# Sixth one-hot table, two double-bank Gram buffers, reordered table products, and the output layer deferred by one tile

A Trainium2 kernel in raw Bass, reviewed for correctness before it was run.

## The reference

~~~python
import numpy as np
import jax
import jax.numpy as jnp
def _softmax(x, axis=-1):
    return jax.nn.softmax(x, axis=axis)
def _gelu(x):
    return jax.nn.gelu(x, approximate=True)
def _silu(x):
    return jax.nn.silu(x)
def _sigmoid(x):
    return jax.nn.sigmoid(x)
def _layernorm(x, axis=-1, eps=1e-05):
    m = jnp.mean(x, axis=axis, keepdims=True)
    v = jnp.var(x, axis=axis, keepdims=True)
    return (x - m) / jnp.sqrt(v + eps)
def _scatter_add(tgt, idx, src, axis=0):
    return tgt.at[idx].add(src)
def _segment_sum(src, seg, n):
    return jax.ops.segment_sum(src, seg, n)
kernel_name = 'mk_dlrm_tower_d1_rec_r8_2349a2'
def setup_inputs(seed: int=0):
    np.random.seed(seed)
    _w = jnp.asarray
    def _rec_inputs():
        import jax
        import jax.numpy as jnp
        _tk = jax.random.key(seed)
        ids = jnp.stack([jax.random.randint(jax.random.fold_in(_tk, 200 + f), (512,), 0, v, jnp.int32) for f, v in enumerate([125000, 12500, 1250, 1250, 12500, 1000, 1000, 1000, 1250, 12500, 12500, 1250, 12500, 12500, 1250, 12500, 1000, 1250, 12500, 1000, 1250, 1250, 1250, 1250, 1000, 1250])], axis=1)
        tbl_0 = 0.05 * jax.random.normal(jax.random.fold_in(_tk, 500 + 0), (125000, 128), jnp.float32)
        tbl_1 = 0.05 * jax.random.normal(jax.random.fold_in(_tk, 500 + 1), (12500, 128), jnp.float32)
        tbl_2 = 0.05 * jax.random.normal(jax.random.fold_in(_tk, 500 + 2), (1250, 128), jnp.float32)
        tbl_3 = 0.05 * jax.random.normal(jax.random.fold_in(_tk, 500 + 3), (1250, 128), jnp.float32)
        tbl_4 = 0.05 * jax.random.normal(jax.random.fold_in(_tk, 500 + 4), (12500, 128), jnp.float32)
        tbl_5 = 0.05 * jax.random.normal(jax.random.fold_in(_tk, 500 + 5), (1000, 128), jnp.float32)
        tbl_6 = 0.05 * jax.random.normal(jax.random.fold_in(_tk, 500 + 6), (1000, 128), jnp.float32)
        tbl_7 = 0.05 * jax.random.normal(jax.random.fold_in(_tk, 500 + 7), (1000, 128), jnp.float32)
        tbl_8 = 0.05 * jax.random.normal(jax.random.fold_in(_tk, 500 + 8), (1250, 128), jnp.float32)
        tbl_9 = 0.05 * jax.random.normal(jax.random.fold_in(_tk, 500 + 9), (12500, 128), jnp.float32)
        tbl_10 = 0.05 * jax.random.normal(jax.random.fold_in(_tk, 500 + 10), (12500, 128), jnp.float32)
        tbl_11 = 0.05 * jax.random.normal(jax.random.fold_in(_tk, 500 + 11), (1250, 128), jnp.float32)
        tbl_12 = 0.05 * jax.random.normal(jax.random.fold_in(_tk, 500 + 12), (12500, 128), jnp.float32)
        tbl_13 = 0.05 * jax.random.normal(jax.random.fold_in(_tk, 500 + 13), (12500, 128), jnp.float32)
        tbl_14 = 0.05 * jax.random.normal(jax.random.fold_in(_tk, 500 + 14), (1250, 128), jnp.float32)
        tbl_15 = 0.05 * jax.random.normal(jax.random.fold_in(_tk, 500 + 15), (12500, 128), jnp.float32)
        tbl_16 = 0.05 * jax.random.normal(jax.random.fold_in(_tk, 500 + 16), (1000, 128), jnp.float32)
        tbl_17 = 0.05 * jax.random.normal(jax.random.fold_in(_tk, 500 + 17), (1250, 128), jnp.float32)
        tbl_18 = 0.05 * jax.random.normal(jax.random.fold_in(_tk, 500 + 18), (12500, 128), jnp.float32)
        tbl_19 = 0.05 * jax.random.normal(jax.random.fold_in(_tk, 500 + 19), (1000, 128), jnp.float32)
        tbl_20 = 0.05 * jax.random.normal(jax.random.fold_in(_tk, 500 + 20), (1250, 128), jnp.float32)
        tbl_21 = 0.05 * jax.random.normal(jax.random.fold_in(_tk, 500 + 21), (1250, 128), jnp.float32)
        tbl_22 = 0.05 * jax.random.normal(jax.random.fold_in(_tk, 500 + 22), (1250, 128), jnp.float32)
        tbl_23 = 0.05 * jax.random.normal(jax.random.fold_in(_tk, 500 + 23), (1250, 128), jnp.float32)
        tbl_24 = 0.05 * jax.random.normal(jax.random.fold_in(_tk, 500 + 24), (1000, 128), jnp.float32)
        tbl_25 = 0.05 * jax.random.normal(jax.random.fold_in(_tk, 500 + 25), (1250, 128), jnp.float32)
        _rk = jax.random.fold_in(_tk, 7)
        r_dense_features = -0.000520686 + 1.00062 * jax.random.normal(jax.random.fold_in(_rk, 101), (512, 128), jnp.float32)
        W_top1 = 0.0405887 * jax.random.normal(jax.random.fold_in(_tk, 801), (607, 512), jnp.float32)
        W_top2 = 0.0441942 * jax.random.normal(jax.random.fold_in(_tk, 802), (512, 256), jnp.float32)
        W_top3 = 0.0625 * jax.random.normal(jax.random.fold_in(_tk, 803), (256, 1), jnp.float32)
        b_top1 = jnp.zeros((512,), jnp.float32)
        b_top2 = jnp.zeros((256,), jnp.float32)
        return (r_dense_features, ids, tbl_0, tbl_1, tbl_2, tbl_3, tbl_4, tbl_5, tbl_6, tbl_7, tbl_8, tbl_9, tbl_10, tbl_11, tbl_12, tbl_13, tbl_14, tbl_15, tbl_16, tbl_17, tbl_18, tbl_19, tbl_20, tbl_21, tbl_22, tbl_23, tbl_24, tbl_25, W_top1, b_top1, W_top2, b_top2, W_top3)
    r_dense_features, ids, tbl_0, tbl_1, tbl_2, tbl_3, tbl_4, tbl_5, tbl_6, tbl_7, tbl_8, tbl_9, tbl_10, tbl_11, tbl_12, tbl_13, tbl_14, tbl_15, tbl_16, tbl_17, tbl_18, tbl_19, tbl_20, tbl_21, tbl_22, tbl_23, tbl_24, tbl_25, W_top1, b_top1, W_top2, b_top2, W_top3 = _rec_inputs()
    def _L0_rec_setup():
        import jax, jax.numpy as jnp
        import numpy as np
        B, F, D = (2048, 26, 128)
        key = jax.random.key(seed)
        k1, k2 = jax.random.split(key)
        dense_features = jax.random.normal(k1, (B, D), dtype=jnp.float32)
        sparse_values = jax.random.normal(k2, (B, F, D), dtype=jnp.float32)
        return {'dense_features': dense_features, 'sparse_values': sparse_values}
    _L0_rec_all = _L0_rec_setup()
    _L0_rec_in = {k: v for k, v in _L0_rec_all.items() if k in ()}
    del _L0_rec_all
    return {'r_dense_features': r_dense_features, 'ids': ids, 'tbl_0': tbl_0, 'tbl_1': tbl_1, 'tbl_2': tbl_2, 'tbl_3': tbl_3, 'tbl_4': tbl_4, 'tbl_5': tbl_5, 'tbl_6': tbl_6, 'tbl_7': tbl_7, 'tbl_8': tbl_8, 'tbl_9': tbl_9, 'tbl_10': tbl_10, 'tbl_11': tbl_11, 'tbl_12': tbl_12, 'tbl_13': tbl_13, 'tbl_14': tbl_14, 'tbl_15': tbl_15, 'tbl_16': tbl_16, 'tbl_17': tbl_17, 'tbl_18': tbl_18, 'tbl_19': tbl_19, 'tbl_20': tbl_20, 'tbl_21': tbl_21, 'tbl_22': tbl_22, 'tbl_23': tbl_23, 'tbl_24': tbl_24, 'tbl_25': tbl_25, 'W_top1': W_top1, 'b_top1': b_top1, 'W_top2': W_top2, 'b_top2': b_top2, 'W_top3': W_top3}
def reference(r_dense_features, ids, tbl_0, tbl_1, tbl_2, tbl_3, tbl_4, tbl_5, tbl_6, tbl_7, tbl_8, tbl_9, tbl_10, tbl_11, tbl_12, tbl_13, tbl_14, tbl_15, tbl_16, tbl_17, tbl_18, tbl_19, tbl_20, tbl_21, tbl_22, tbl_23, tbl_24, tbl_25, W_top1, b_top1, W_top2, b_top2, W_top3):
    import jax
    import jax.numpy as jnp
    def _L0_rec_ref(dense_features, sparse_values):
        import jax, jax.numpy as jnp
        import numpy as np
        B, F, D = (2048, 26, 128)
        sd = jnp.einsum('bfd,bd->bf', sparse_values, dense_features)
        ss = jnp.einsum('bfd,bgd->bfg', sparse_values, sparse_values)
        iu, ju = jnp.triu_indices(F, k=1)
        pairs = ss[:, iu, ju]
        return jnp.concatenate([dense_features, sd, pairs], axis=1)
    e = jnp.stack([tbl_0[ids[:, 0]], tbl_1[ids[:, 1]], tbl_2[ids[:, 2]], tbl_3[ids[:, 3]], tbl_4[ids[:, 4]], tbl_5[ids[:, 5]], tbl_6[ids[:, 6]], tbl_7[ids[:, 7]], tbl_8[ids[:, 8]], tbl_9[ids[:, 9]], tbl_10[ids[:, 10]], tbl_11[ids[:, 11]], tbl_12[ids[:, 12]], tbl_13[ids[:, 13]], tbl_14[ids[:, 14]], tbl_15[ids[:, 15]], tbl_16[ids[:, 16]], tbl_17[ids[:, 17]], tbl_18[ids[:, 18]], tbl_19[ids[:, 19]], tbl_20[ids[:, 20]], tbl_21[ids[:, 21]], tbl_22[ids[:, 22]], tbl_23[ids[:, 23]], tbl_24[ids[:, 24]], tbl_25[ids[:, 25]]], axis=1)
    z = _L0_rec_ref(r_dense_features, e)
    z = z.reshape(z.shape[0], -1)
    h = jnp.concatenate([z, r_dense_features], axis=1)
    h = jnp.maximum(h @ W_top1 + b_top1, 0.0)
    h = jnp.maximum(h @ W_top2 + b_top2, 0.0)
    y = h @ W_top3
    return y
_drawn_inputs = setup_inputs
def setup_inputs(seed=0):
    import zlib
    import numpy as np
    out = dict(_drawn_inputs(seed))
    spreads = {'b_top1': (0.0, 0.1), 'b_top2': (0.0, 0.1)}
    factors = {}
    for name, (base, spread) in spreads.items():
        noise = np.random.default_rng([zlib.crc32(name.encode()), seed]).standard_normal(out[name].shape)
        drawn = base * np.exp(spread * noise) if base else spread * noise
        out[name] = jnp.asarray(drawn.astype(out[name].dtype))
    for name, factor in factors.items():
        out[name] = (out[name] * factor).astype(out[name].dtype)
    return out
~~~

## The kernel before

This version passed the check below.

~~~python
from contextlib import ExitStack
import concourse.bass as bass
from concourse import mybir
F32 = mybir.dt.float32
F32R = mybir.dt.float32r
I32 = mybir.dt.int32
ALU = mybir.AluOpType
ACT = mybir.ActivationFunctionType
P = 128
BATCH, D, FIELDS = 512, 128, 26
H1, H2 = 512, 256
TILES = BATCH // P
SLOTS = FIELDS + 1
PITCH = 32
QUADS = P // PITCH
FIRST_B = 3
STEPS = (SLOTS - FIRST_B) // QUADS
assert STEPS * QUADS == SLOTS - FIRST_B
COPIES = 2
OC1, OC2 = H1 // P, H2 // P
HOT_ROWS = 1000
HOT = [5, 6, 7, 16, 19]
NHOT = len(HOT)
KT = 8
KP = HOT_ROWS // KT
KP_A = KP // 16 * 16
KS_ACT = [[4, 5, 6], [4, 5], [4, 5], [4, 5], [4, 5], [4, 5]]
RUNS_DVE = [[(0, 2), (2, 4), (7, 8)],
            [(0, 2), (2, 4), (6, 8)],
            [(0, 2), (2, 4), (6, 8)],
            [(0, 2), (2, 4), (6, 8)],
            [(0, 2), (2, 4), (6, 8)],
            [(0, 2), (2, 4), (6, 8)]]
RING = 3
TABLE_RING = 4
EARLY = 1 + NHOT
SLOT_TABLES = HOT + [f for f in range(FIELDS) if f not in HOT]
COLD = SLOT_TABLES[NHOT:]
BATCHES, _slot = [], EARLY
for _n in [len(COLD) - 18, 4, 4, 4, 4, 2]:
    BATCHES.append((_slot, _n))
    _slot += _n
assert _slot == SLOTS
NB = len(BATCHES)
NB_DVE, NB_ACT = len(BATCHES[0::2]), len(BATCHES[1::2])
assert NB <= 2 * (NHOT - 2)
COLS = QUADS * FIELDS
PARTS = 8
BANKS = 1
BUFS = 4 // BANKS
PER_BANK = P // QUADS // PARTS // BANKS
BANK = 512
FOLD_DVE, FOLD_ACT = [0, 1], [2, 3]
def build(nc, ins, out):
    with ExitStack() as ctx:
        def sb(name, shape, dt=F32):
            return ctx.enter_context(nc.sbuf_tensor(name, shape, dt))
        def ps(name, shape):
            return ctx.enter_context(nc.psum_tensor(name, shape, F32))
        def sem(name):
            return ctx.enter_context(nc.semaphore(name))
        ids = sb("ids_sb", [P, TILES, FIELDS], I32)
        dense = sb("dense", [P, TILES, D])
        ident = sb("ident", [P, P])
        rows = sb("rows", [P, len(COLD), D])
        early = sb("early", [P, EARLY, BATCH])
        vecs = sb("vecs", [P, P, PITCH])
        dots = sb("dots", [P, STEPS, P])
        w1_dense = sb("w1_dense", [P, 2, H1])
        w1_fold = sb("w1_fold", [P, H1])
        w1_dots = sb("w1_dots", [P, STEPS, H1])
        w2 = sb("w2", [P, OC1, H2])
        w3 = sb("w3", [P, OC2])
        b1 = sb("b1", [P, OC1])
        b2 = sb("b2", [P, OC2])
        h1 = sb("h1", [P, OC1, P])
        h2 = sb("h2", [P, OC2, P])
        y = sb("y", [P, TILES])
        hot_ids = sb("hot_ids", [NHOT, BATCH], I32)
        hot_ids_r = sb("hot_ids_r", [NHOT, BATCH], F32R)
        ones_row = sb("ones_row", [NHOT, NHOT, P])
        ones_row_r = sb("ones_row_r", [NHOT, NHOT, P], F32R)
        table = sb("table", [P, TABLE_RING, KT, D])
        table_hi = sb("table_hi", [P, NHOT, KT, D], F32R)
        table_lo = sb("table_lo", [P, NHOT, KT, D], F32R)
        row_id = sb("row_id", [P, KT])
        minus_row_id = sb("minus_row_id", [P, KT])
        distance = sb("distance", [P, 3, BATCH])
        one_hot = sb("one_hot", [P, RING, KT, BATCH], F32R)
        ps_dve = ps("ps_dve", [P, 4, P])
        ps_act = ps("ps_act", [P, 4, P])
        ps_gram = ps("ps_gram", [P, BUFS * BANKS, BANK])
        ps_h_bank = ps("ps_h_bank", [P, 2, BANK])
        ps_h_dve = ps_h_bank[:, 0, 0:H1 // 2].rearrange("h (o p) -> h o p", p=P)
        ps_h_act = ps_h_bank[:, 1, 0:H1 // 2].rearrange("h (o p) -> h o p", p=P)
        ps_h2_dve, ps_h2_act = ps_gram[:, 0, 0:P], ps_gram[:, 1, 0:P]
        ps_y = ps_gram[:, 2, 0:1]
        ps_pick = ps_gram[:, 2:4, :]
        ps_ids = ps_gram[:, 0:2, :]
        s_ids = sem("s_ids")
        s_dense = sem("s_dense")
        s_hot_ids = sem("s_hot_ids")
        s_table = [sem(f"s_table{i}") for i in range(NHOT)]
        s_w1 = sem("s_w1")
        s_w2 = sem("s_w2")
        s_zero = sem("s_zero")
        s_ident = sem("s_ident")
        s_row_id = sem("s_row_id")
        s_minus = sem("s_minus")
        s_pad = sem("s_pad")
        s_w1_fold = sem("s_w1_fold")
        s_ones = sem("s_ones")
        s_ones_row = sem("s_ones_row")
        s_ones_row_r = sem("s_ones_row_r")
        s_hot_ids_r = sem("s_hot_ids_r")
        s_ps_ids = sem("s_ps_ids")
        s_distance = sem("s_distance")
        s_hi = sem("s_hi")
        s_lo = sem("s_lo")
        s_hot_dve = sem("s_hot_dve")
        s_hot_act = sem("s_hot_act")
        s_picked = sem("s_picked")
        s_pick_read = sem("s_pick_read")
        s_rows = [sem(f"s_rows{g}") for g in range(NB)]
        s_dense_tp = sem("s_dense_tp")
        s_tp = sem("s_tp")
        s_dve_read = sem("s_dve_read")
        s_act_read = sem("s_act_read")
        s_early = sem("s_early")
        s_gram = sem("s_gram")
        s_spare_dve = sem("s_spare_dve")
        s_spare_act = sem("s_spare_act")
        s_fold_dve = sem("s_fold_dve")
        s_fold_act = sem("s_fold_act")
        s_h1_dve = sem("s_h1_dve")
        s_h1_act = sem("s_h1_act")
        s_h2 = sem("s_h2")
        s_y = sem("s_y")
        s_h_dve_read = sem("s_h_dve_read")
        s_h_act_read = sem("s_h_act_read")
        s_h2_dve_read = sem("s_h2_dve_read")
        s_h2_act_read = sem("s_h2_act_read")
        s_y_read = sem("s_y_read")
        s_out = sem("s_out")
        DENSE_READ = 1
        def wait_reuse(eng, s, count):
            if not (isinstance(count, int) and count <= 0):
                eng.wait_ge(s, count)
        def steps_made(steps, i, n=0):
            return sum(len(x) for x in steps[:i]) + n
        def slots_block(g):
            s0, n = BATCHES[g]
            return vecs[:, :, s0:s0 + n].rearrange("d p f -> d f p")
        def fold_blocks(samples, part, quads=(), spare=False):
            src = ps_gram[:, part % BUFS * BANKS:(part % BUFS + 1) * BANKS, 0:PER_BANK * COLS].rearrange(
                "a k (g s c) -> a k g s c", g=PER_BANK, s=QUADS)
            dst = dots[:, :, :].rearrange("a j (h k g s) -> a h s k g j", h=PARTS, k=BANKS, g=PER_BANK)
            for s in samples:
                if spare:
                    yield dst[0:PITCH, part, s], src[PITCH * s:PITCH * (s + 1), :, :, s, 0:STEPS]
                for q in () if spare else quads:
                    rows = PITCH if q > 0 else SLOTS
                    yield (dst[PITCH * q:PITCH * q + rows, part, s],
                           src[PITCH * s:PITCH * s + rows, :, :, s, FIRST_B - 1 + q:FIELDS:QUADS])
        block = ctx.enter_context(nc.Block())
        @block.sync
        def _(sp):
            def load_table(i):
                whole = ins[f"tbl_{HOT[i]}"].rearrange("(p k) d -> p k d", k=KT)
                if i >= TABLE_RING:
                    sp.wait_ge(s_lo, i - TABLE_RING + 1)
                sp.dma_start(table[0:KP_A, i % TABLE_RING], whole[0:KP_A]).then_inc(s_table[i], 16)
                sp.dma_start(table[KP_A:KP, i % TABLE_RING], whole[KP_A:KP]).then_inc(s_table[i], 16)
            sp.dma_start(ids[:, :, :], ins["ids"].rearrange("(p t) f -> p t f", t=TILES)).then_inc(s_ids, 16)
            sp.dma_start(hot_ids[:, :], ins["hot_ids"]).then_inc(s_hot_ids, 16)
            load_table(0)
            sp.dma_start(dense[:, :, :], ins["r_dense_features"].rearrange("(p t) d -> p t d", t=TILES)
                         ).then_inc(s_dense, 16)
            load_table(1)
            for i in range(2, NHOT):
                sp.wait_ge(s_hi, i - 1)
                load_table(i)
            sp.wait_ge(s_hi, NHOT - 1)
            sp.dma_start(w1_dense[:, :, :], ins["w1_dense"]).then_inc(s_w1, 16)
            sp.dma_start(w1_dots[:, :, :], ins["w1_dots"]).then_inc(s_w1, 16)
            sp.dma_start(b1[:, :], ins["b_top1"]).then_inc(s_w1, 16)
            sp.dma_start(w2[:, :, :], ins["W_top2"]).then_inc(s_w2, 16)
            sp.dma_start(b2[:, :], ins["b_top2"]).then_inc(s_w2, 16)
            sp.dma_start(w3[:, :], ins["W_top3"]).then_inc(s_w2, 16)
            sp.wait_ge(s_y_read, TILES)
            sp.dma_start(out.rearrange("(p t) o -> p (t o)", t=TILES), y[:, :]).then_inc(s_out, 16)
            sp.wait_ge(s_out, 16)
        @block.gpsimd
        def _(pool):
            nc.gpsimd.memset(ones_row[:, :, :], 1.0).then_inc(s_ones, 1)
            pool.wait_ge(s_ones, 1)
            nc.gpsimd.affine_select(out=ones_row[:, :, :], in_=ones_row[:, :, :], compare_op=ALU.is_equal, fill=0.0,
                                    base=0, pattern=[[-1, NHOT], [0, P]], channel_multiplier=1
                                    ).then_inc(s_ones_row, 1)
            nc.gpsimd.memset(ident[:, :], 0.0).then_inc(s_zero, 1)
            nc.gpsimd.iota(row_id[:, :], [[1, KT]], base=0, channel_multiplier=KT,
                           allow_small_or_imprecise_dtypes=True).then_inc(s_row_id, 1)
            pool.wait_ge(s_zero, 1)
            nc.gpsimd.affine_select(out=ident[:, :], in_=ident[:, :], compare_op=ALU.not_equal, fill=1.0,
                                    base=0, pattern=[[-1, P]], channel_multiplier=1).then_inc(s_ident, 1)
            pool.wait_ge(s_ids, 16)
            for t in range(TILES):
                for g, (s0, n) in enumerate(BATCHES):
                    if t >= 1:
                        pool.wait_ge(s_tp, (t - 1) * NB + g + 1)
                    for slot in range(s0, s0 + n):
                        f = SLOT_TABLES[slot - 1]
                        pool.indirect_dma_start(
                            out=rows[:, slot - EARLY, :], out_offset=None, in_=ins[f"tbl_{f}"],
                            in_offset=bass.IndirectOffsetOnAxis(ap=ids[:, t, f:f + 1], axis=0),
                        ).then_inc(s_rows[g], 16)
        @block.tensor
        def _(pe):
            def spread_ids(i):
                if i >= 2:
                    pe.wait_ge(s_hot_dve, steps_made(RUNS_DVE, i - 1))
                    pe.wait_ge(s_distance, steps_made(KS_ACT, i - 1))
                for bank in (ps_ids, ps_h_bank):
                    last = pe.matmul(bank[:, i % 2, :], ones_row_r[:, i, :], hot_ids_r[:, :],
                                     start=True, stop=True)
                last.then_inc(s_ps_ids, 1)
            def pick(i):
                pe.wait_ge(s_hi, i + 1)
                if i >= 2:
                    pe.wait_ge(s_pick_read, i - 1)
                for k in range(KT):
                    if k == KT // 2 and i + 2 < NHOT:
                        spread_ids(i + 2)
                    if k in KS_ACT[i]:
                        pe.wait_ge(s_hot_act, steps_made(KS_ACT, i, KS_ACT[i].index(k) + 1))
                    for n, (k0, _) in enumerate(RUNS_DVE[i]):
                        if k == k0:
                            pe.wait_ge(s_hot_dve, steps_made(RUNS_DVE, i, n + 1))
                    if k == 0:
                        pe.wait_ge(s_lo, i + 1)
                    for part in (table_hi, table_lo):
                        last = pe.matmul(ps_pick[:, i % 2, :], part[0:KP, i, k, :], one_hot[0:KP, i % RING, k, :],
                                         start=(part is table_hi and k == 0), stop=(part is table_lo and k == KT - 1))
                last.then_inc(s_picked, 1)
            def transposes(t, g):
                s0, n = BATCHES[g]
                pe.wait_ge(s_rows[g], t * (16 * n) + 16 * n)
                if g % 2 == 0:
                    bank = ps_dve
                    pe.wait_ge(s_dve_read, t * NB_DVE + (DENSE_READ + g // 2))
                else:
                    bank = ps_act
                    wait_reuse(pe, s_act_read, t * NB_ACT + g // 2)
                for k in range(n):
                    last = pe.transpose(bank[:, k, :], rows[:, s0 - EARLY + k, :], ident[:, :])
                last.then_inc(s_tp, 1)
            def dense_part(t, bank, o0, s_read):
                wait_reuse(pe, s_read, t * (OC1 // 2))
                for o in range(OC1 // 2):
                    pe.matmul(bank[:, o, :], w1_fold[:, (o0 + o) * P:(o0 + o + 1) * P],
                              early[:, 0, bass.ds(t * P, P)], start=(o == 0), stop=False,
                              skip_group_check=True)
            def pe_tile(t, following=True):
                def next_transposes(*batches):
                    for g in batches if following else ():
                        transposes(t + 1, g)
                pe.wait_ge(s_early, t + 1)
                pe.wait_ge(s_dve_read, t * NB_DVE + (DENSE_READ + NB_DVE))
                pe.wait_ge(s_act_read, t * NB_ACT + NB_ACT)
                for part in range(PARTS):
                    if part == BUFS // 2:
                        pe.wait_ge(s_pick_read, NHOT)
                        wait_reuse(pe, s_y_read, t)
                    if part >= BUFS:
                        pe.wait_ge(s_fold_dve, t * PARTS + (part - BUFS + 1))
                        pe.wait_ge(s_fold_act, t * PARTS + (part - BUFS + 1))
                    for g in range(BANKS * PER_BANK):
                        p0 = QUADS * (part * BANKS * PER_BANK + g)
                        c0 = g % PER_BANK * COLS
                        last = pe.matmul(ps_gram[:, part % BUFS * BANKS + g // PER_BANK, c0:c0 + COLS],
                                         vecs[:, p0:p0 + QUADS, :], vecs[:, p0:p0 + QUADS, 1:SLOTS],
                                         start=True, stop=True)
                    last.then_inc(s_gram, 1)
                dense_part(t, ps_h_act, OC1 // 2, s_h_act_read)
                next_transposes(0, 1)
                pe.wait_ge(s_fold_dve, t * PARTS + PARTS)
                pe.wait_ge(s_fold_act, t * PARTS + PARTS)
                for bank, o0, s_done in ((ps_h_act, OC1 // 2, s_h1_act), (ps_h_dve, 0, s_h1_dve)):
                    for o in range(OC1 // 2):
                        for j in range(STEPS):
                            last = pe.matmul(bank[:, o, :], w1_dots[:, j, (o0 + o) * P:(o0 + o + 1) * P],
                                             dots[:, j, :], start=False, stop=(j == STEPS - 1),
                                             skip_group_check=True)
                    last.then_inc(s_done, 1)
                next_transposes(2, 3)
                for c in (2, 3, 0, 1):
                    pe.wait_ge(s_h_act_read if c >= 2 else s_h_dve_read, t * 2 + (c % 2 + 1))
                    for bank, o in ((ps_h2_act, 1), (ps_h2_dve, 0)):
                        last = pe.matmul(bank, w2[:, c, o * P:(o + 1) * P], h1[:, c, :],
                                         start=(c == 2), stop=(c == 1))
                        if c == 1:
                            last.then_inc(s_h2, 1)
                next_transposes(4)
                pe.wait_ge(s_h2_dve_read, t + 1)
                pe.wait_ge(s_h2_act_read, t + 1)
                for c in range(OC2):
                    last = pe.matmul(ps_y, h2[:, c, :], w3[:, c:c + 1], start=(c == 0), stop=(c == OC2 - 1))
                last.then_inc(s_y, 1)
                next_transposes(*range(5, NB))
                if following:
                    dense_part(t + 1, ps_h_dve, 0, s_h_dve_read)
            pe.wait_ge(s_ones_row_r, 1)
            pe.wait_ge(s_hot_ids_r, 1)
            spread_ids(0)
            spread_ids(1)
            pe.wait_ge(s_ident, 1)
            pe.wait_ge(s_dense, 16)
            for t in range(TILES):
                last = pe.transpose(ps_dve[:, t, :], dense[:, t, :], ident[:, :])
            last.then_inc(s_dense_tp, 1)
            for i in range(NHOT):
                pick(i)
                if i >= 1:
                    for g in range(2 * i - 2, min(2 * i, NB)):
                        transposes(0, g)
            pe.wait_ge(s_pad, 1)
            pe.wait_ge(s_w1, 48)
            pe.wait_ge(s_w2, 48)
            pe.wait_ge(s_w1_fold, 1)
            dense_part(0, ps_h_dve, 0, s_h_dve_read)
            pe_tile(0)
            with pe.Fori(1, TILES - 1) as t:
                pe_tile(t)
            pe_tile(TILES - 1, following=False)
        @block.vector
        def _(dve):
            dve.wait_ge(s_ones_row, 1)
            nc.vector.tensor_copy(ones_row_r[:, :, :], ones_row[:, :, :]).then_inc(s_ones_row_r, 1)
            nc.vector.memset(vecs[:, :, SLOTS + COPIES:PITCH], 0.0).then_inc(s_pad, 1)
            dve.wait_ge(s_row_id, 1)
            def one_hots(i):
                dve.wait_ge(s_ps_ids, i + 1)
                if i >= RING:
                    dve.wait_ge(s_picked, i - RING + 1)
                for n, (k0, k1) in enumerate(RUNS_DVE[i]):
                    shape = [KP, k1 - k0, BATCH]
                    nc.vector.tensor_tensor(
                        one_hot[0:KP, i % RING, k0:k1, :],
                        ps_ids[0:KP, i % 2, :].unsqueeze(1).to_broadcast(shape),
                        row_id[0:KP, k0:k1].unsqueeze(2).to_broadcast(shape), ALU.is_equal).then_inc(s_hot_dve, 1)
                    if n == 0:
                        dve.wait_ge(s_hi, i + 1)
                        nc.vector.tensor_sub(table_lo[0:KP, i], table[0:KP, i % TABLE_RING],
                                             table_hi[0:KP, i].bitcast(F32)).then_inc(s_lo, 1)
                        if i == 2:
                            dve.wait_ge(s_dense_tp, 1)
                            nc.vector.tensor_copy(early[:, 0, :], ps_dve[:, :, :].rearrange("d t p -> d (t p)")
                                                  ).then_inc(s_dve_read, 1)
                        if i >= 3:
                            read_transposed(0, 2 * (i - 3))
            def read_transposed(t, g):
                dve.wait_ge(s_tp, t * NB + (g + 1))
                nc.vector.tensor_copy(slots_block(g), ps_dve[:, 0:BATCHES[g][1], :]).then_inc(s_dve_read, 1)
            for i in range(NHOT):
                one_hots(i)
            for g in range(2 * (NHOT - 3), NB, 2):
                read_transposed(0, g)
            dve.wait_ge(s_w1, 48)
            nc.vector.tensor_add(w1_fold[:, :], w1_dense[:, 0, :], w1_dense[:, 1, :]).then_inc(s_w1_fold, 1)
            dve.wait_ge(s_w2, 48)
            def dve_tile(t, following=True):
                def read_next(*batches):
                    for g in batches if following else ():
                        if g % 2 == 0:
                            read_transposed(t + 1, g)
                for part in range(PARTS):
                    dve.wait_ge(s_gram, t * PARTS + (part + 1))
                    for dst, src in fold_blocks(FOLD_DVE, part, spare=True):
                        last = nc.vector.tensor_copy(dst, src)
                    last.then_inc(s_spare_dve, 1)
                    for dst, src in fold_blocks(FOLD_DVE, part, quads=(1, 2, 3)):
                        nc.vector.tensor_copy(dst, src)
                    dve.wait_ge(s_spare_dve, t * PARTS + (part + 1))
                    for dst, src in fold_blocks(FOLD_DVE, part, quads=(0,)):
                        last = nc.vector.tensor_copy(dst, src)
                    last.then_inc(s_fold_dve, 1)
                read_next(0)
                dve.wait_ge(s_h1_dve, t + 1)
                for o in range(OC1 // 2):
                    nc.vector.tensor_scalar(h1[:, o, :], ps_h_dve[:, o, :], b1[:, o:o + 1], 0.0,
                                            ALU.add, ALU.max).then_inc(s_h_dve_read, 1)
                read_next(2)
                dve.wait_ge(s_h2, t * OC2 + OC2)
                nc.vector.tensor_scalar(h2[:, 0, :], ps_h2_dve, b2[:, 0:1], 0.0,
                                        ALU.add, ALU.max).then_inc(s_h2_dve_read, 1)
                read_next(4)
                dve.wait_ge(s_y, t + 1)
                nc.vector.tensor_copy(y[:, bass.ds(t, 1)], ps_y).then_inc(s_y_read, 1)
                read_next(*range(5, NB))
            dve_tile(0)
            with dve.Fori(1, TILES - 1) as t:
                dve_tile(t)
            dve_tile(TILES - 1, following=False)
        @block.scalar
        def _(act):
            act.wait_ge(s_hot_ids, 16)
            nc.scalar.copy(hot_ids_r[:, :], hot_ids[:, :]).then_inc(s_hot_ids_r, 1)
            act.wait_ge(s_row_id, 1)
            nc.scalar.mul(minus_row_id[:, :], row_id[:, :], -1.0).then_inc(s_minus, 1)
            def read_picked(i):
                act.wait_ge(s_picked, i + 1)
                nc.scalar.copy(early[:, 1 + i, :], ps_pick[:, i % 2, :]).then_inc(s_pick_read, 1)
            def read_transposed(t, g):
                act.wait_ge(s_tp, t * NB + (g + 1))
                nc.scalar.copy(slots_block(g), ps_act[:, 0:BATCHES[g][1], :]).then_inc(s_act_read, 1)
            def place_copies(t):
                nc.scalar.copy(vecs[:, :, SLOTS:SLOTS + COPIES].rearrange("d p f -> d f p"),
                               early[:, 0:COPIES, bass.ds(t * P, P)])
            def place_early(t):
                act.wait_ge(s_gram, t * PARTS)
                place_copies(t)
                nc.scalar.copy(vecs[:, :, 0:EARLY].rearrange("d p f -> d f p"),
                               early[:, :, bass.ds(t * P, P)]).then_inc(s_early, 1)
            def round_table(i):
                act.wait_ge(s_table[i], 32)
                nc.scalar.copy(table_hi[0:KP, i], table[0:KP, i % TABLE_RING]).then_inc(s_hi, 1)
            round_table(0)
            act.wait_ge(s_minus, 1)
            for i in range(NHOT):
                if i >= 1:
                    act.wait_ge(s_hot_act, steps_made(KS_ACT, i))
                act.wait_ge(s_ps_ids, i + 1)
                for n, k in enumerate(KS_ACT[i]):
                    nc.scalar.activation(distance[0:KP, n, :], ps_h_bank[0:KP, i % 2, :], ACT.Abs,
                                         bias=minus_row_id[0:KP, k:k + 1]).then_inc(s_distance, 1)
                if i >= 2:
                    read_picked(i - 2)
                if i >= 3:
                    read_transposed(0, 2 * i - 5)
                if i >= RING:
                    act.wait_ge(s_picked, i - RING + 1)
                for n, k in enumerate(KS_ACT[i]):
                    act.wait_ge(s_distance, steps_made(KS_ACT, i, n + 1))
                    nc.scalar.activation(one_hot[0:KP, i % RING, k, :], distance[0:KP, n, :], ACT.Relu,
                                         bias=1.0, scale=-1.0).then_inc(s_hot_act, 1)
                if i + 1 < NHOT:
                    round_table(i + 1)
            read_picked(NHOT - 2)
            for g in range(2 * NHOT - 5, NB, 2):
                read_transposed(0, g)
            act.wait_ge(s_dve_read, DENSE_READ)
            act.wait_ge(s_pick_read, NHOT - 1)
            place_copies(0)
            nc.scalar.copy(vecs[:, :, 0:NHOT].rearrange("d p f -> d f p"), early[:, 0:NHOT, 0:P])
            act.wait_ge(s_picked, NHOT)
            nc.scalar.copy(vecs[:, :, NHOT:EARLY].rearrange("d p f -> d (f p)"),
                           ps_pick[:, (NHOT - 1) % 2, 0:P]).then_inc(s_early, 1)
            read_picked(NHOT - 1)
            act.wait_ge(s_pick_read, NHOT)
            act.wait_ge(s_w1, 48)
            act.wait_ge(s_w2, 48)
            def act_tile(t, following=True):
                def read_next(*batches):
                    for g in batches if following else ():
                        if g % 2 == 1:
                            read_transposed(t + 1, g)
                for part in range(PARTS):
                    act.wait_ge(s_gram, t * PARTS + (part + 1))
                    for dst, src in fold_blocks(FOLD_ACT, part, spare=True):
                        last = nc.scalar.copy(dst, src)
                    last.then_inc(s_spare_act, 1)
                    for dst, src in fold_blocks(FOLD_ACT, part, quads=(1, 2, 3)):
                        nc.scalar.copy(dst, src)
                    act.wait_ge(s_spare_act, t * PARTS + (part + 1))
                    for dst, src in fold_blocks(FOLD_ACT, part, quads=(0,)):
                        last = nc.scalar.copy(dst, src)
                    last.then_inc(s_fold_act, 1)
                read_next(1)
                if following:
                    place_early(t + 1)
                act.wait_ge(s_h1_act, t + 1)
                for o in range(OC1 // 2, OC1):
                    nc.scalar.activation(h1[:, o, :], ps_h_act[:, o - OC1 // 2, :], ACT.Relu,
                                         bias=b1[:, o:o + 1]).then_inc(s_h_act_read, 1)
                read_next(3)
                act.wait_ge(s_h2, t * OC2 + 1)
                nc.scalar.activation(h2[:, 1, :], ps_h2_act, ACT.Relu,
                                     bias=b2[:, 1:2]).then_inc(s_h2_act_read, 1)
                read_next(*range(5, NB))
            act_tile(0)
            with act.Fori(1, TILES - 1) as t:
                act_tile(t)
            act_tile(TILES - 1, following=False)
def lay_out(inputs):
    import numpy as np
    arrays = {n: np.ascontiguousarray(inputs[n])
              for n in ["r_dense_features", "ids"] + [f"tbl_{f}" for f in range(FIELDS)]}
    arrays["hot_ids"] = np.ascontiguousarray(
        arrays["ids"][:, HOT].reshape(P, TILES, NHOT).transpose(2, 1, 0).reshape(NHOT, BATCH))
    w1 = np.asarray(inputs["W_top1"])
    pairs = w1[D:D + SLOTS * (SLOTS - 1) // 2]
    row_of = {pair: r for r, pair in enumerate((a, b) for a in range(SLOTS) for b in range(a + 1, SLOTS))}
    vector = [0] + [1 + f for f in SLOT_TABLES]
    arrays["w1_dense"] = np.ascontiguousarray(np.stack([w1[:D], w1[-D:]], axis=1))
    w1_dots = np.zeros((P, STEPS, H1), w1.dtype)
    places = [(PITCH * ((b - FIRST_B) % QUADS) + a, (b - FIRST_B) // QUADS, a, b)
              for b in range(FIRST_B, SLOTS) for a in range(b)]
    places += [(SLOTS + a, b - 1, a, b) for b in range(1, FIRST_B) for a in range(b)]
    for p, j, a, b in places:
        w1_dots[p, j] = pairs[row_of[min(vector[a], vector[b]), max(vector[a], vector[b])]]
    arrays["w1_dots"] = w1_dots
    arrays["b_top1"] = np.ascontiguousarray(np.asarray(inputs["b_top1"]).reshape(OC1, P).T)
    arrays["b_top2"] = np.ascontiguousarray(np.asarray(inputs["b_top2"]).reshape(OC2, P).T)
    arrays["W_top2"] = np.ascontiguousarray(np.asarray(inputs["W_top2"]).reshape(OC1, P, H2).transpose(1, 0, 2))
    arrays["W_top3"] = np.ascontiguousarray(np.asarray(inputs["W_top3"]).reshape(OC2, P).T)
    return arrays
def kernel(**inputs):
    import concourse.bacc as bacc
    from concourse.bass_utils import run_bass_kernel_spmd
    nc = bacc.Bacc("TRN2", target_bir_lowering=False, num_devices=1)
    arrays = lay_out(inputs)
    ins = {n: nc.dram_tensor(f"in_{n}", a.shape, mybir.dt.from_np(a.dtype), kind="ExternalInput").ap()
           for n, a in arrays.items()}
    out = nc.dram_tensor("out_y", (BATCH, 1), F32, kind="ExternalOutput").ap()
    build(nc, ins, out)
    r = run_bass_kernel_spmd(nc, [{f"in_{n}": a for n, a in arrays.items()}], core_ids=[0])
    return r.results[0]["out_y"]
~~~

## The change

The change moves a sixth 1000-row table (24) from the indirect gathers to the one-hot matmul path. It folds the Gram products in four parts of two PSUM banks instead of eight parts of one, so there are fewer and larger fold copies. The rounding-residue product runs after the second high product, so TensorE can start before VectorE has made `table_lo`. The last layer of a tile runs inside the next tile's Gram phase, which takes the wait for `h2` out of the tile's tail.

~~~diff
--- before.py
+++ after.py
@@ -18,9 +18,9 @@
 assert STEPS * QUADS == SLOTS - FIRST_B
 COPIES = 2
 OC1, OC2 = H1 // P, H2 // P
 HOT_ROWS = 1000
-HOT = [5, 6, 7, 16, 19]
+HOT = [5, 6, 7, 16, 19, 24]
 NHOT = len(HOT)
 KT = 8
 KP = HOT_ROWS // KT
 KP_A = KP // 16 * 16
@@ -44,11 +44,10 @@
 NB = len(BATCHES)
 NB_DVE, NB_ACT = len(BATCHES[0::2]), len(BATCHES[1::2])
 assert NB <= 2 * (NHOT - 2)
 COLS = QUADS * FIELDS
-PARTS = 8
-BANKS = 1
-BUFS = 4 // BANKS
+PARTS = 4
+BANKS = 2
 PER_BANK = P // QUADS // PARTS // BANKS
 BANK = 512
 FOLD_DVE, FOLD_ACT = [0, 1], [2, 3]
 def build(nc, ins, out):
@@ -88,14 +87,14 @@
         distance = sb("distance", [P, 3, BATCH])
         one_hot = sb("one_hot", [P, RING, KT, BATCH], F32R)
         ps_dve = ps("ps_dve", [P, 4, P])
         ps_act = ps("ps_act", [P, 4, P])
-        ps_gram = ps("ps_gram", [P, BUFS * BANKS, BANK])
+        ps_gram = ps("ps_gram", [P, 2 * BANKS, BANK])
         ps_h_bank = ps("ps_h_bank", [P, 2, BANK])
         ps_h_dve = ps_h_bank[:, 0, 0:H1 // 2].rearrange("h (o p) -> h o p", p=P)
         ps_h_act = ps_h_bank[:, 1, 0:H1 // 2].rearrange("h (o p) -> h o p", p=P)
         ps_h2_dve, ps_h2_act = ps_gram[:, 0, 0:P], ps_gram[:, 1, 0:P]
-        ps_y = ps_gram[:, 2, 0:1]
+        ps_y = ps_gram[:, 0, PER_BANK * COLS:PER_BANK * COLS + 1]
         ps_pick = ps_gram[:, 2:4, :]
         ps_ids = ps_gram[:, 0:2, :]
         s_ids = sem("s_ids")
         s_dense = sem("s_dense")
@@ -151,9 +150,9 @@
         def slots_block(g):
             s0, n = BATCHES[g]
             return vecs[:, :, s0:s0 + n].rearrange("d p f -> d f p")
         def fold_blocks(samples, part, quads=(), spare=False):
-            src = ps_gram[:, part % BUFS * BANKS:(part % BUFS + 1) * BANKS, 0:PER_BANK * COLS].rearrange(
+            src = ps_gram[:, part % 2 * BANKS:(part % 2 + 1) * BANKS, 0:PER_BANK * COLS].rearrange(
                 "a k (g s c) -> a k g s c", g=PER_BANK, s=QUADS)
             dst = dots[:, :, :].rearrange("a j (h k g s) -> a h s k g j", h=PARTS, k=BANKS, g=PER_BANK)
             for s in samples:
                 if spare:
@@ -227,21 +226,25 @@
             def pick(i):
                 pe.wait_ge(s_hi, i + 1)
                 if i >= 2:
                     pe.wait_ge(s_pick_read, i - 1)
+                def products(k, part):
+                    return pe.matmul(ps_pick[:, i % 2, :], part[0:KP, i, k, :], one_hot[0:KP, i % RING, k, :],
+                                     start=(part is table_hi and k == 0), stop=(part is table_lo and k == KT - 1))
                 for k in range(KT):
                     if k == KT // 2 and i + 2 < NHOT:
                         spread_ids(i + 2)
                     if k in KS_ACT[i]:
                         pe.wait_ge(s_hot_act, steps_made(KS_ACT, i, KS_ACT[i].index(k) + 1))
                     for n, (k0, _) in enumerate(RUNS_DVE[i]):
                         if k == k0:
                             pe.wait_ge(s_hot_dve, steps_made(RUNS_DVE, i, n + 1))
-                    if k == 0:
+                    products(k, table_hi)
+                    if k == 1:
                         pe.wait_ge(s_lo, i + 1)
-                    for part in (table_hi, table_lo):
-                        last = pe.matmul(ps_pick[:, i % 2, :], part[0:KP, i, k, :], one_hot[0:KP, i % RING, k, :],
-                                         start=(part is table_hi and k == 0), stop=(part is table_lo and k == KT - 1))
+                        products(0, table_lo)
+                    if k >= 1:
+                        last = products(k, table_lo)
                 last.then_inc(s_picked, 1)
             def transposes(t, g):
                 s0, n = BATCHES[g]
                 pe.wait_ge(s_rows[g], t * (16 * n) + 16 * n)
@@ -259,30 +262,39 @@
                 for o in range(OC1 // 2):
                     pe.matmul(bank[:, o, :], w1_fold[:, (o0 + o) * P:(o0 + o + 1) * P],
                               early[:, 0, bass.ds(t * P, P)], start=(o == 0), stop=False,
                               skip_group_check=True)
-            def pe_tile(t, following=True):
+            def layer_3(t):
+                for c in range(OC2):
+                    last = pe.matmul(ps_y, h2[:, c, :], w3[:, c:c + 1], start=(c == 0), stop=(c == OC2 - 1))
+                last.then_inc(s_y, 1)
+            def pe_tile(t, first=False, following=True):
                 def next_transposes(*batches):
                     for g in batches if following else ():
                         transposes(t + 1, g)
                 pe.wait_ge(s_early, t + 1)
                 pe.wait_ge(s_dve_read, t * NB_DVE + (DENSE_READ + NB_DVE))
                 pe.wait_ge(s_act_read, t * NB_ACT + NB_ACT)
+                wait_reuse(pe, s_h2_dve_read, t)
+                wait_reuse(pe, s_h2_act_read, t)
                 for part in range(PARTS):
-                    if part == BUFS // 2:
+                    if part == 1:
                         pe.wait_ge(s_pick_read, NHOT)
-                        wait_reuse(pe, s_y_read, t)
-                    if part >= BUFS:
-                        pe.wait_ge(s_fold_dve, t * PARTS + (part - BUFS + 1))
-                        pe.wait_ge(s_fold_act, t * PARTS + (part - BUFS + 1))
+                    if part >= 2:
+                        pe.wait_ge(s_fold_dve, t * PARTS + (part - 1))
+                        pe.wait_ge(s_fold_act, t * PARTS + (part - 1))
                     for g in range(BANKS * PER_BANK):
                         p0 = QUADS * (part * BANKS * PER_BANK + g)
                         c0 = g % PER_BANK * COLS
-                        last = pe.matmul(ps_gram[:, part % BUFS * BANKS + g // PER_BANK, c0:c0 + COLS],
+                        last = pe.matmul(ps_gram[:, part % 2 * BANKS + g // PER_BANK, c0:c0 + COLS],
                                          vecs[:, p0:p0 + QUADS, :], vecs[:, p0:p0 + QUADS, 1:SLOTS],
                                          start=True, stop=True)
                     last.then_inc(s_gram, 1)
                 dense_part(t, ps_h_act, OC1 // 2, s_h_act_read)
+                if not first:
+                    pe.wait_ge(s_fold_dve, t * PARTS + (PARTS - 1))
+                    pe.wait_ge(s_fold_act, t * PARTS + (PARTS - 1))
+                    layer_3(t - 1)
                 next_transposes(0, 1)
                 pe.wait_ge(s_fold_dve, t * PARTS + PARTS)
                 pe.wait_ge(s_fold_act, t * PARTS + PARTS)
                 for bank, o0, s_done in ((ps_h_act, OC1 // 2, s_h1_act), (ps_h_dve, 0, s_h1_dve)):
@@ -292,22 +304,17 @@
                                              dots[:, j, :], start=False, stop=(j == STEPS - 1),
                                              skip_group_check=True)
                     last.then_inc(s_done, 1)
                 next_transposes(2, 3)
+                wait_reuse(pe, s_y_read, t)
                 for c in (2, 3, 0, 1):
                     pe.wait_ge(s_h_act_read if c >= 2 else s_h_dve_read, t * 2 + (c % 2 + 1))
                     for bank, o in ((ps_h2_act, 1), (ps_h2_dve, 0)):
                         last = pe.matmul(bank, w2[:, c, o * P:(o + 1) * P], h1[:, c, :],
                                          start=(c == 2), stop=(c == 1))
                         if c == 1:
                             last.then_inc(s_h2, 1)
-                next_transposes(4)
-                pe.wait_ge(s_h2_dve_read, t + 1)
-                pe.wait_ge(s_h2_act_read, t + 1)
-                for c in range(OC2):
-                    last = pe.matmul(ps_y, h2[:, c, :], w3[:, c:c + 1], start=(c == 0), stop=(c == OC2 - 1))
-                last.then_inc(s_y, 1)
-                next_transposes(*range(5, NB))
+                next_transposes(*range(4, NB))
                 if following:
                     dense_part(t + 1, ps_h_dve, 0, s_h_dve_read)
             pe.wait_ge(s_ones_row_r, 1)
             pe.wait_ge(s_hot_ids_r, 1)
@@ -327,12 +334,15 @@
             pe.wait_ge(s_w1, 48)
             pe.wait_ge(s_w2, 48)
             pe.wait_ge(s_w1_fold, 1)
             dense_part(0, ps_h_dve, 0, s_h_dve_read)
-            pe_tile(0)
+            pe_tile(0, first=True)
             with pe.Fori(1, TILES - 1) as t:
                 pe_tile(t)
             pe_tile(TILES - 1, following=False)
+            pe.wait_ge(s_h2_dve_read, TILES)
+            pe.wait_ge(s_h2_act_read, TILES)
+            layer_3(TILES - 1)
         @block.vector
         def _(dve):
             dve.wait_ge(s_ones_row, 1)
             nc.vector.tensor_copy(ones_row_r[:, :, :], ones_row[:, :, :]).then_inc(s_ones_row_r, 1)
@@ -367,9 +377,12 @@
                 read_transposed(0, g)
             dve.wait_ge(s_w1, 48)
             nc.vector.tensor_add(w1_fold[:, :], w1_dense[:, 0, :], w1_dense[:, 1, :]).then_inc(s_w1_fold, 1)
             dve.wait_ge(s_w2, 48)
-            def dve_tile(t, following=True):
+            def read_y(t):
+                dve.wait_ge(s_y, t + 1)
+                nc.vector.tensor_copy(y[:, bass.ds(t, 1)], ps_y).then_inc(s_y_read, 1)
+            def dve_tile(t, first=False, following=True):
                 def read_next(*batches):
                     for g in batches if following else ():
                         if g % 2 == 0:
                             read_transposed(t + 1, g)
@@ -383,8 +396,10 @@
                     dve.wait_ge(s_spare_dve, t * PARTS + (part + 1))
                     for dst, src in fold_blocks(FOLD_DVE, part, quads=(0,)):
                         last = nc.vector.tensor_copy(dst, src)
                     last.then_inc(s_fold_dve, 1)
+                if not first:
+                    read_y(t - 1)
                 read_next(0)
                 dve.wait_ge(s_h1_dve, t + 1)
                 for o in range(OC1 // 2):
                     nc.vector.tensor_scalar(h1[:, o, :], ps_h_dve[:, o, :], b1[:, o:o + 1], 0.0,
@@ -392,16 +407,14 @@
                 read_next(2)
                 dve.wait_ge(s_h2, t * OC2 + OC2)
                 nc.vector.tensor_scalar(h2[:, 0, :], ps_h2_dve, b2[:, 0:1], 0.0,
                                         ALU.add, ALU.max).then_inc(s_h2_dve_read, 1)
-                read_next(4)
-                dve.wait_ge(s_y, t + 1)
-                nc.vector.tensor_copy(y[:, bass.ds(t, 1)], ps_y).then_inc(s_y_read, 1)
-                read_next(*range(5, NB))
-            dve_tile(0)
+                read_next(*range(4, NB))
+            dve_tile(0, first=True)
             with dve.Fori(1, TILES - 1) as t:
                 dve_tile(t)
             dve_tile(TILES - 1, following=False)
+            read_y(TILES - 1)
         @block.scalar
         def _(act):
             act.wait_ge(s_hot_ids, 16)
             nc.scalar.copy(hot_ids_r[:, :], hot_ids[:, :]).then_inc(s_hot_ids_r, 1)
~~~

## The check

The check is the build for the chip, then a run in the instruction-level simulator with its race detector on. The run must end, and the outputs must be finite and agree with the reference within bounds. The ways it can end:

A. it passes
B. a data race: two accesses to the same memory (SBUF, PSUM or DRAM) that nothing orders, a PSUM bank conflict among them
C. a semaphore race: a wait that different increments can meet, or an increment or clear that is not ordered with a wait and can change what the wait sees
D. deadlock or hang: instructions wait on each other for ever, whether the build finds the cycle, the simulator stops, or the run times out
E. NaN or inf turns up in an output or on the way
F. wrong values: finite, but they differ from the reference by more than the check allows
G. a read of memory that was never written or still holds another tile's data, or an access out of bounds
H. the build refuses the kernel: no space, an operand or instruction that the hardware rules do not allow, or a check of the builder such as low-precision accumulation
I. the chip stops the program with an error

## The review, before the run

**ps_y and Gram bank 0 (least trusted).** `ps_y` is now column 416 of bank 0, because PER_BANK = 128/4/4/2 = 4 and COLS = 104. Parts 0 and 2 use columns 0:416 of banks 0 and 1. Layer 2 uses columns 0:128 of the same two banks.
- `layer_3(t - 1)` runs after part 3 is issued and waits for both fold counts at `t * PARTS + (PARTS - 1)`. Parts 0 to 2 have then been read, and only banks 2 and 3 are still being folded.
- VectorE reads y after `s_y >= t`. TensorE writes only `ps_dve`, `ps_act` and `ps_h_bank` until `wait_reuse(pe, s_y_read, t)`, then layer 2 opens bank 0.
- Part 0 of the next tile waits for `s_h2_dve_read` and `s_h2_act_read` at t, so no `h2` reader remains.
- After the loop, `layer_3(TILES - 1)` waits for both at 4.
- The Trainium skill's PSUM page says a starting matmul clears the written-bits of its whole bank. No accumulation group in bank 0 is open when another starts there.

**Part buffers.** Parts 0 and 2 use banks 0 and 1; parts 1 and 3 use banks 2 and 3. Part 2 waits for fold 4t+1 and part 3 for 4t+2. Tile 0's part 0 overwrites `ps_ids`, whose last reads are covered by `s_hot_dve` in `pick(5)`. Part 1 overwrites `ps_pick` and waits `s_pick_read >= NHOT`. VectorE and ScalarE fold different quadrants.

**Fold layout.** `(h k g s)` is 4·2·4·4 = 128, and matmul g goes to bank `g // 4`, column `g % 4 * 104`, which matches. Source and destination are both [32, 2, 4, 6], or 27 rows for q = 0. That is three free dimensions, within the operand form.

**h2 and y.** `layer_3(t - 1)` precedes layer 2 of tile t on TensorE. The `s_h2` that releases the next `h2` writes therefore follows its reads. `s_y` and `s_y_read` each get three increments from tiles 1 to 3 and one after the loop, which makes the 4 that sync waits for. `read_y(t - 1)` writes columns 0 to 3 once each.

**Order across engines.** VectorE blocks in `read_y` before `read_next(0)`. TensorE needs only folds already issued to reach `layer_3`, and it needs no batch-0 read until batch 2. There is no cycle. Transposes still run 0 to 5, and each reader takes three batches per tile, matching NB_DVE = NB_ACT = 3.

**Six hot tables.** Table 24 has 1000 rows. EARLY = 7, COLD has 20 entries, and the batches are 2, 4, 4, 4, 4, 2, ending at slot 27. `KS_ACT` and `RUNS_DVE` already have six rows.
- In the prologue VectorE reads batches 0, 2, 4 at i = 3, 4, 5. ScalarE reads 1, 3, 5 at the same i. Both clean-up ranges are empty.
- The transposes they need follow picks 1, 2 and 3. The last pair waits for reads of batches 2 and 3, made at i = 4, which do not depend on pick 4.
- `load_table(5)` reuses ring slot 1 after `s_lo >= 2` and `s_hi >= 4`.
- `spread_ids(5)` waits for reads through i = 3.

**pick.** `products(0, table_hi)` starts the group. At k = 1 come the high product, the `s_lo` wait, then the low products for 0 and 1. Each k gets one high and one low product, and the stop falls on low k = 7. `s_picked` is attached to that last matmul.

**Space.** SBUF sums to about 203.8 thousand bytes per partition, against roughly 208 KiB (212,992) usable by the Trainium skill's SBUF page. PSUM stays at eight banks.

**Leftovers and numerics.** No use of `BUFS` remains. `lay_out` derives the weight order from `SLOT_TABLES`, so it follows the new slot order. The high/low split covers table 24 as it does the others. `t - 1` on a loop value is new, but it is plain arithmetic on the same kind of value as `t + 1`. Spare rows and zero padding are written as before.

Chances: A 0.87, B 0.03, C 0.01, D 0.03, E 0.005, F 0.02, G 0.01, H 0.02, I 0.005.

Forecast: A.

## The result

The version passed the check.

## Which parts matter

Each of these was run through the same check:

- the change without its part at lines 303 to 335 (from `next_transposes(4)`) of the kernel before: read memory that it had not written, or went out of bounds ("RuntimeError: Attempt to read data for sbuf tensor h2 (id: 21) accessed memory that's uninitialized")
- the change without its part at lines 371 to 404 (from `def dve_tile(t, following=True):`) of the kernel before: deadlocked ("DeadlockException: Deadlock detected! / simulate(): machine quiescent with 16 timeline(s) still parked — deadlock: /   core 0 I-1070: parked on SemWait { wait: SyncWait { sync_type: semaphore, id: 148, ant_name: Some("s_y"), wait_mode: sem_ge_imm, wait_value: Some(1), wait_reg: None }, receive_overhead_ns: 7 }")

## Why

**The deferred layer on its first trip.** Tile 0 has no earlier `h2`, so TensorE must skip the deferred call. The lines that do this are `if not first:` and `pe_tile(0, first=True)`.

The run without lines 303 to 335 shows what the skip is for. That run calls plain `pe_tile(0)`, while `if not first:` stays in the body. TensorE then issues `layer_3(-1)` after tile 0's Gram parts, before layer 2 of tile 0 exists. The fold waits ahead of it say nothing about `h2`, and the run stopped with "Attempt to read data for sbuf tensor h2 (id: 21) accessed memory that's uninitialized". The call after the loop, `layer_3(TILES - 1)`, was left out too, and the old layer 3 in the tile's tail was kept, but the run ended before either could matter.

**Where y is read.** In the passing version VectorE issues all four folds of a tile, then `read_y(t - 1)`. TensorE needs fold counts 4t+1, 4t+2 and 4t+3 to reach `layer_3(t - 1)`. All three come before VectorE's wait, and ScalarE's folds do not wait for y, so this wait closes no cycle.

The run without lines 371 to 404 keeps the older order on VectorE. There `dve.wait_ge(s_y, t + 1)` stands in tile 0's tail, ahead of tile 1's folds. TensorE's `layer_3(0)` stands in tile 1, after part 2's wait for `t * PARTS + (part - 1)` = 5 folds. VectorE has made only 4 and waits for `s_y` to reach 1; TensorE waits for the fifth fold. The tool printed I-1070 parked on `s_y` with value 1, a wait that stands in VectorE's code. TensorE's place is worked out from the code and was not printed.

**PSUM bank 0.** Parts 0 and 2 use columns 0:416, `ps_y` is column 416, and layer 2 uses columns 0:128.
- `layer_3(t - 1)` waits for both fold counts at `t * PARTS + (PARTS - 1)`, so the readers of part 2 are done. Part 3 is in banks 2 and 3.
- `wait_reuse(pe, s_y_read, t)` keeps layer 2 out of the bank until y is read.
- `wait_reuse(pe, s_h2_dve_read, t)` and its ScalarE twin keep the next part 0 out until the layer 2 sums have been read from banks 0 and 1; they also put the writes of `h2` before `layer_3` reads it.

Had `ps_y` stayed at `ps_gram[:, 2, 0:1]`, the layer could write into part 3's bank while its fold was unfinished (not run). A wait for one fold fewer would let it write bank 0 while part 2 was still being read (not run).

**Reuse of `h2`.** TensorE issues `layer_3(t - 1)` before layer 2 of tile t. The `s_h2` increment that lets the next `h2` be written therefore follows the last reads of the old one.

**Counts.** `s_y` and `s_y_read` rise in tiles 1, 2 and 3 and once after the loop. That makes the 4 in `sp.wait_ge(s_y_read, TILES)`.

**Table products.** The group starts on high k = 0 and stops on low k = 7. The call `products(0, table_lo)` runs once per table, at k = 1, after the `s_lo` wait. Losing it would drop one residue term (not run).

**Sixth table.** Six tables leave 20 gathered slots in batches 2, 4, 4, 4, 4, 2. Both readers take three batches per tile, as `NB_DVE` and `NB_ACT` count. SBUF comes to 203,792 bytes per partition.

The two runs settle that the first-trip skip and the move of the y read are needed. They do not test each bank wait, the new product order or the sixth table one by one. No time is shown.

## On a chip

The pass leaves open whether the bank accesses stay apart on silicon: VectorE and ScalarE fold different 32-partition quadrants of one bank at once. The Trainium skill's PSUM page reports such pairs as clean on trn2, and the code keeps TensorE out of those banks meanwhile. Whether the deferred layer saves time is not shown.

## The review in hindsight

The forecast was right. The deciding step was placing both engines in code order: "VectorE blocks in `read_y` before `read_next(0)`. TensorE needs only folds already issued to reach `layer_3`". The run with VectorE's part left out had the y wait ahead of the next tile's folds, and it deadlocked on that wait.

The bank 0 and part buffer paragraphs also traced the Gram parts, layer 2 and `ps_y` to waits, with column 416 and the count `t * PARTS + (PARTS - 1)`.

One gap is real. The review never names `first=True`. It counts "three increments from tiles 1 to 3", which presumes that tile 0 skips the layer, but it does not quote the guard or say what tile 0 would read without it. The run without lines 303 to 335 failed there, on an `h2` that had never been written. Quoting `pe_tile(0, first=True)` beside `if not first:` would have closed that suspicion.

## What to carry to other kernels

When a stage is put off to the next loop trip, check that the first trip skips it on every engine that takes part, and that one call follows the loop. Without the skip here, the stage read a buffer that nothing had written. Move the consumer's wait together with the producer's work: list what the producer must still receive before it reaches the stage, and see that the consumer issues its own share of it before it waits, and that no other engine's share depends on that wait.
